# A change to a kernel

A Trainium2 kernel in raw Bass. Each change is traced through the code before it is run; then its result is given, and at the end why.

## The inputs

The reference program's inputs, by name, type and shape:

~~~text
x: float32 [16, 64, 256]
ctx_768: float32 [16, 1024, 192]
L0_xattn_Wq: float32 [256, 256]
L0_xattn_bq: float32 [256]
L0_xattn_Wk: float32 [256, 192]
L0_xattn_bk: float32 [256]
L0_xattn_Wv: float32 [256, 192]
L0_xattn_bv: float32 [256]
L0_attn_w_qkv: float32 [256, 768]
L0_attn_ln_w: float32 [256]
L0_attn_w_proj: float32 [256, 256]
L0_ffn_gate_w: float32 [8, 256]
L0_ffn_w1: float32 [8, 256, 704]
L0_ffn_w2: float32 [8, 704, 256]
L0_ffn_w3: float32 [8, 256, 704]
L0_ffn_sw1: float32 [256, 384]
L0_ffn_sw2: float32 [384, 256]
L0_ffn_sw3: float32 [256, 384]
L1_xattn_Wq: float32 [256, 256]
L1_xattn_bq: float32 [256]
L1_xattn_Wkv: float32 [512, 192]
L1_xattn_bkv: float32 [512]
L1_xattn_Wo: float32 [256, 256]
L1_xattn_bo: float32 [256]
L1_attn_attention_mask: int32 [4, 512]
L1_attn_ln_attn_g: float32 [256]
L1_attn_ln_attn_b: float32 [256]
L1_attn_Wq: float32 [256, 256]
L1_attn_bq: float32 [256]
L1_attn_Wk: float32 [256, 256]
L1_attn_bk: float32 [256]
L1_attn_Wv: float32 [256, 256]
L1_attn_bv: float32 [256]
L1_attn_ln_conv_g: float32 [256]
L1_attn_ln_conv_b: float32 [256]
L1_attn_conv_w: float32 [256, 64, 4]
L1_attn_conv_b: float32 [256]
L1_attn_ln_boom_g: float32 [256]
L1_attn_ln_boom_b: float32 [256]
L1_attn_Wb: float32 [1024, 256]
L1_attn_bb: float32 [1024]
L1_attn_Wu: float32 [256, 1024]
L1_attn_bu: float32 [256]
L1_ffn_router_W: float32 [256, 8]
L1_ffn_router_b: float32 [8]
L1_ffn_W1: float32 [8, 256, 1024]
L1_ffn_b1: float32 [8, 1024]
L1_ffn_W2: float32 [8, 1024, 256]
L1_ffn_b2: float32 [8, 256]
L2_xattn_Wq: float32 [256, 512]
L2_xattn_Wk: float32 [192, 512]
L2_xattn_Wv: float32 [192, 512]
L2_xattn_Wo: float32 [512, 256]
L2_xattn_bo: float32 [256]
L2_attn_theta_log: float32 [128]
L2_attn_nu_log: float32 [128]
L2_attn_gamma_log: float32 [128]
L2_attn_B_re: float32 [128, 256]
L2_attn_B_im: float32 [128, 256]
L2_attn_C_re: float32 [256, 128]
L2_attn_C_im: float32 [256, 128]
L2_attn_D: float32 [256]
L2_ffn_Wg: float32 [256, 8]
L2_ffn_bg: float32 [8]
L2_ffn_W1: float32 [8, 256, 1024]
L2_ffn_W2: float32 [8, 256, 1024]
L2_ffn_W3: float32 [8, 1024, 256]
L3_xattn_Wq: float32 [256, 512]
L3_xattn_Wk: float32 [192, 512]
L3_xattn_Wv: float32 [192, 512]
L3_xattn_Wo: float32 [512, 256]
L3_xattn_bo: float32 [256]
L3_attn_in_proj_w: float32 [256, 1024]
L3_attn_conv_w: float32 [512, 1, 3]
L3_attn_conv_b: float32 [512]
L3_attn_x_proj_w: float32 [512, 544]
L3_attn_dt_proj_w: float32 [512, 512]
L3_attn_dt_proj_b: float32 [512]
L3_attn_out_proj_w: float32 [512, 256]
L3_attn_A_log: float32 [512, 16]
L3_attn_D_param: float32 [512]
L3_ffn_k0: bool [512, 1024]
L3_ffn_k1: bool [1024, 1024]
L3_ffn_k2: bool [1024, 256]
L3_ffn_s0: float32 []
L3_ffn_s1: float32 []
L3_ffn_s2: float32 []
~~~

## The kernel

This version passes the check below. Parts that the changes do not touch are left out, as marked.

~~~python
import concourse.bass as bass
from concourse import mybir
from contextlib import ExitStack
F32 = mybir.dt.float32
F32R = mybir.dt.float32r
U8 = mybir.dt.uint8
I32 = mybir.dt.int32
ALU = mybir.AluOpType
ACT = mybir.ActivationFunctionType
AX = mybir.AxisListType
P = 128
B, S, D = 16, 64, 256
T = B * S
NT = T // P
DC = D // P
SK, CC = 1024, 192
C1 = CC - P
KT = SK // P
HALF = 512
HT = NT // 2
EPS = 1e-5
# ... lines 22 to 32 stand in the diff
        self.gathered = [nc.alloc_semaphore(f"rows_gathered_{n}") for n in range(len(LANDINGS))]
# ... lines 34 to 38 left out
        self.slots_gathered = [nc.alloc_semaphore(f"slots_gathered_{n}") for n in range(len(LANDINGS))]
        self.slots_gathered_early = [nc.alloc_semaphore(f"early_slots_gathered_{n}") for n in range(2)]
        self.far = nc.alloc_semaphore("weights_of_later_stages")
# ... lines 42 to 51 left out
        for to, source in loads:
# ... lines 53 to 57 left out
class Stage:
    def __init__(self, chip):
        self.chip, self.nc = chip, chip.nc
        self.mine = list(chip.sets[chip.stages % 2])
        self.other = chip.sets[(chip.stages + 1) % 2]
        self.first = chip.stages == 0
        chip.stages += 1
        self.stack = ExitStack()
# ... lines 66 to 70 left out
    def sbuf(self, *shape, dtype=F32):
        self.chip.names = n = self.chip.names + 1
        return self.stack.enter_context(self.nc.sbuf_tensor(f"buf{n}", list(shape), dtype))
    def psum(self, *shape):
        self.chip.names = n = self.chip.names + 1
        return self.stack.enter_context(self.nc.psum_tensor(f"acc{n}", list(shape), F32))
    def sems(self, n):
        return [self.mine.pop() for _ in range(n)]
# ... lines 79 to 81 left out
        return self.stack.enter_context(self.nc.Block(no_gpsimd_drain=True))
# ... lines 83 to 87 left out
class Chain:
    def __init__(self, eng, sem, base=0):
        self.eng, self.sem, self.base, self.n = eng, sem, base, 0
    def link(self, ins):
        self.n += 1
        ins.then_inc(self.sem, 1)
        self.eng.wait_ge(self.sem, self.base + self.n)
class Statistics:
    def __init__(self, chip, st, src, twice=False, ahead=False):
        self.src, self.twice, self.n, self.ahead = src, twice, chip.norm, ahead
        self.measured, self.rooted = st.sems(2)
        self.raw = st.sbuf(P, NT, 6)
    def tile(self, dve, j):
        n = self.n
        if self.ahead and j == NT - 1:
            return
        dve.bn_stats(self.raw[:, j, :], self.src[:, j, :]).then_inc(self.measured, 1)
        dve.wait_ge(self.measured, 2 * j + 1)
        dve.bn_aggr(n.mv[:, j, :], self.raw[:, j, :]).then_inc(self.measured, 1)
# ... lines 107 to 115 left out
        c.link(dve.scalar_tensor_tensor(out=n.shift[:, :], in0=n.mv[:, :, 0], scalar=-1.0, in1=n.rstd[:, :],
                                        op0=ALU.mult, op1=ALU.mult))
# ... lines 118 to 123 left out
    def root(self, act):
        n = self.n
        if self.ahead:
            act.wait_ge(self.measured, 2)
            act.activation(n.std[:, 0:1], n.mv[:, 0, 1:2], ACT.Sqrt, bias=n.eps[:, 0:1])
            return
        act.wait_ge(self.measured, 2 * NT)
        act.activation(n.std[:, :], n.mv[:, :, 1], ACT.Sqrt, bias=n.eps[:, 0:1]).then_inc(self.rooted, 1)
        if self.twice:
            act.wait_ge(self.measured, 2 * NT + 3)
            act.activation(n.std[:, :], n.var[:, :], ACT.Sqrt, bias=n.eps[:, 0:1]).then_inc(self.rooted, 1)
class Ahead:
    def __init__(self, chip, st, statistics, keep, tiles):
        self.chip, self.statistics, self.keep, self.tiles = chip, statistics, keep, tiles
        self.links = 0
        self.rooted, self.inverted, self.normed, self.turned = st.sems(4)
        chip.normed_tiles = tiles
    def normalise(self, pool, tiles):
        n, s, at = self.chip.norm, self.statistics, slice(tiles.start, tiles.stop)
        pool.wait_ge(s.measured, 2 * tiles.stop)
        c = Chain(pool, self.rooted, self.links)
        c.link(pool.tensor_scalar(n.spread[:, at], n.mv[:, at, 1], EPS, None, ALU.add))
        c.link(pool.tensor_tensor(n.rstd[:, at], n.spread[:, at], n.minus_half[:, at], ALU.pow))
        self.links += c.n
        for j in tiles:
            pool.tensor_scalar(self.keep[:, j, :], s.src[:, j, :], n.mv[:, j, 0:1], n.rstd[:, j:j + 1],
                               ALU.subtract, ALU.mult).then_inc(self.normed, 1)
    def wait_normed(self, eng):
        eng.wait_ge(self.normed, self.tiles)
    def root(self, act, j):
        n = self.chip.norm
        act.wait_ge(self.statistics.measured, 2 * j + 2)
        act.activation(n.std[:, j:j + 1], n.mv[:, j, 1:2], ACT.Sqrt, bias=n.eps[:, 0:1]).then_inc(self.rooted, 1)
# ... lines 157 to 160 left out
    def scale(self, pool):
        n, s = self.chip.norm, self.statistics
        for j in range(self.tiles):
            pool.wait_ge(self.inverted, j + 1)
            pool.tensor_scalar(self.keep[:, j, :], s.src[:, j, :], n.mv[:, j, 0:1], n.rstd[:, j:j + 1],
                               ALU.subtract, ALU.mult).then_inc(self.normed, 1)
# ... lines 167 to 172 left out
    def copy(self, act, acc, dst, gain=None):
        act.wait_ge(self.turned, 1)
        for c in range(DC):
            if gain is None:
# ... lines 177 to 182 stand in the diff
        self.spread, self.minus_half = sb(P, NT), sb(P, NT)
        self.var, self.std, self.rstd, self.shift, self.rstd2, self.shift2 = (sb(P, NT) for _ in range(6))
def idle_products(chip, pe, acc, n):
    for _ in range(n):
# ... lines 187 to 192 stand in the diff
    def wait(self, eng, h):
        if not self.first:
# ... lines 195 to 201 left out
def normed_jobs(chip, src, keep, dst, ident, jobs, loads=(), gain=None, twice=False, sets=(), setup=None, early=None,
                at=None, then=None, nbanks=4, also=None, stats=None, own=None, each_half=None, rest_at=None, ahead=None, both=False):
# ... lines 204 to 213 stand in the diff
        done = {"act": act_done, "dve": dve_done, "steps": steps, "act_steps": act_steps}
        early, then, at = early or {}, then or {}, at or {}
        statistics = Statistics(chip, st, stats, ahead=ahead is not None) if stats is not None else None
        next_norm = Ahead(chip, st, statistics, ahead, NT - 1) if ahead is not None else None
# ... lines 218 to 226 stand in the diff
                for c in range(DC):
                    ins = pe.transpose(turned[c][j // HT][:, tile(j % HT)], keep[:, j, tile(c)], ident[:, :])
# ... lines 229 to 237 left out
        for _, _, _, on, _ in jobs:
            counts[on] += 1
            turn.append(counts[on])
        if rest_at is None:
            rest_at = next((i for i, job in enumerate(jobs) if job[0]), len(jobs))
        block = st.block()
        def to(c, h):
# ... lines 245 to 253 left out
        def _(sync):
            st.clear_other_set(sync)
            chip.load_far(sync, loads)
            if also is not None:
# ... lines 258 to 266 stand in the diff
                dve.wait_ge(last_rooted, 1)
                dve.reciprocal(rstd[:, first:NT], n.std[:, first:NT]).then_inc(last_measured, 1)
                dve.wait_ge(last_measured, 3)
            for j in by_vector:
                dve.tensor_scalar(keep[:, j, :], src[:, j, :], n.mv[:, j, 0:1], rstd[:, j:j + 1],
                                  ALU.subtract, ALU.mult).then_inc(dve_normed, 1)
            for buffer, value in sets:
                dve.memset(buffer, value).then_inc(cleared, 1)
            if "dve" in early:
                early["dve"](dve)
            if first and both:
                dve.wait_ge(features_turned, HT)
                dve.tensor_copy(to(1, 1), source(1, 1)).then_inc(dve_copied, 1)
            for h in range(0 if first else 2):
                dve.wait_ge(features_turned, 4 * h + 4)
                if gain is None:
                    dve.tensor_copy(to(1, h), source(1, h)).then_inc(dve_copied, 1)
                else:
                    dve.tensor_scalar(to(1, h), source(1, h), gain[:, 0, 1:2], gain[:, 1, 1:2], ALU.mult, ALU.add
# ... lines 286 to 296 stand in the diff
                if on == "dve":
                    dve.wait_ge(filled, i + 1)
                    write(dve, banks[i % nbanks][rows(r), 0:w]).then_inc(dve_done, 1)
# ... lines 300 to 303 left out
            if statistics:
# ... lines 305 to 316 stand in the diff
                    copy_by_act(act, c, 1).then_inc(act_copied, 1)
            for h in range(0 if first else 2):
                act.wait_ge(features_turned, 4 * h + 4)
# ... lines 320 to 329 stand in the diff
                if on == "act":
                    act.wait_ge(filled, i + 1)
                    write(act, banks[i % nbanks][rows(r), 0:w]).then_inc(act_done, 1)
            if "act" in then:
                then["act"](act, done)
            if next_norm:
                next_norm.wait_normed(act)
# ... lines 337 to 372 left out
def matmul_jobs(chip, jobs, loads, setup=None, nbanks=6, then=None, stats=None, twice=False, ahead=(), also=None, first=None,
                between=None):
    nc = chip.nc
    with Stage(chip) as st:
        banks = [st.psum(P, HALF) for _ in range(nbanks)]
        loaded, prepared, filled, act_done, dve_done, steps, act_steps, pool_steps = st.sems(8)
# ... lines 379 to 381 left out
        for _, _, on, _ in jobs:
            counts[on] += 1
            turn.append(counts[on])
        statistics = Statistics(chip, st, stats, twice=twice) if stats is not None else None
# ... lines 386 to 462 left out
def halves(h):
    return slice(h * HALF, (h + 1) * HALF)
# ... lines 465 to 468 left out
    def __init__(self, chip, sb, w):
        self.chip = chip
        self.par, self.restart = sb(P, 3), sb(P, S)
        self.tmp, self.scratch = sb(P, 8), sb(P, 2, S)
        self.cos, self.sin = sb(P, S + 1), sb(P, S + 1)
        self.drive_cos, self.drive_sin, self.minus_cos, self.minus_sin = (sb(P, S) for _ in range(4))
        self.loads = [(self.par[:, n:n + 1], w["L2_attn_" + x]) for n, x in enumerate(("theta_log", "nu_log", "gamma_log"))
                      ] + [(self.restart[:, :], w["L2_attn_restart"].partition_broadcast(P))]
        self.theta, self.rate, self.gamma, self.size = (self.tmp[:, n:n + 1] for n in range(4))
        self.steps = 0
    def exponents(self, act):
        chip, par = self.chip, self.par
# ... lines 481 to 484 left out
        act.activation(self.size, self.rate, ACT.Exp, scale=-1.0).then_inc(chip.lam_ready, 1)
# ... lines 486 to 530 left out
        sb = buffers(chip, es)
# ... lines 532 to 534 left out
        back = [sb(P, T) for _ in range(4)]
# ... lines 536 to 609 left out
    views, at = [], 0
# ... lines 611 to 623 left out
    def sb(*shape, dtype=F32):
        chip.names = n = chip.names + 1
        return es.enter_context(chip.nc.sbuf_tensor(f"buf{n}", list(shape), dtype))
    return sb
def tile(j):
    return slice(j * P, (j + 1) * P)
# ... lines 630 to 632 left out
def binary_mlp(chip, X, xn, xnT, ident, w, front, ahead):
    F = 1024
# ... lines 635 to 637 left out
        sb = buffers(chip, es)
# ... lines 639 to 766 left out
def conv_pool_mlp(chip, X, xn, xnT, ident, w, front, ahead):
    K, F = 4, 1024
# ... lines 769 to 772 left out
        sb = buffers(chip, es)
# ... lines 774 to 908 left out
        normed_jobs(chip, H, xn, aT, ident, [], gain=gains[:, 1], stats=H, ahead=xn, own=pooled,
                    then={"act": lambda act, done: work["act"](act)})
        g = sb(P, FC, T)
        jobs = []
# ... lines 913 to 917 left out
        normed_jobs(chip, H, xn, aT, ident, jobs, gain=gains[:, 2], rest_at=2)
        jobs = []
# ... lines 920 to 926 left out
        matmul_jobs(chip, jobs, [], stats=X, ahead=ahead)
E = 8
def peeled(eng, n, first=1, last=0):
# ... lines 930 to 937 left out
    jobs = []
# ... lines 939 to 944 left out
    normed_jobs(chip, X, xn, xnT, ident, jobs, loads=loads, both=True, then={"dve": lambda dve, done: chip.wait_far(dve)})
class Choice:
    def __init__(self, sb, logits, K):
        self.logits, self.K = logits, K
        self.by_expert, self.all_by_expert, self.upto = sb(P, K, E, NT), sb(P, E, NT), sb(P, E, NT)
        self.picks = self.by_expert[:, :, :, :].rearrange("p k e j -> p k j e")
        self.both = self.all_by_expert[:, :, :].rearrange("p e j -> p j e")
        self.hit, self.rest, self.ex, self.place = (sb(P, NT, E) for _ in range(4))
        self.part, self.top, self.best = sb(P, K, NT, E), sb(P, NT), sb(P, NT)
# ... lines 954 to 993 left out
    def shift(self, dve):
# ... lines 995 to 998 left out
    def weigh(self, c, dve, scale, over_all):
        K = self.K
# ... lines 1001 to 1012 left out
TILES = 26
def routing_tables(sb, w, first_rows=False):
# ... lines 1015 to 1019 left out
def routed_experts(chip, X, xn, xnT, ident, logits, K, tables, width, gated, loads_of, ahead, shared=None):
    nc = chip.nc
    by_products = shared is None
    bias = not gated
# ... lines 1024 to 1027 left out
    with ExitStack() as es:
        sb = buffers(chip, es)
        choice = Choice(sb, logits, K)
        tiles, base, grid = sb(P, E), sb(P, E), sb(P, TILES * E)
        behind, lower, tile_rows, descending, ascending, restart = (tables[n] for n in (
            "behind", "lower", "tile_rows", "descending", "ascending", "restart"))
        ones, tile_expert, half = sb(P, P), sb(P, TILES), sb(1, 2)
        expert_int, rounds_int = sb(1, TILES, dtype=I32), sb(1, 2, dtype=I32)
        row, scale = sb(P, K, NT), sb(P, K, NT)
        row_int = sb(P, K, NT, dtype=I32)
        def place(c, dve, pos, count):
            g = grid[:, 0:E * E].rearrange("p (a b) -> p a b", b=E)
            square = [P, E, E]
            c.link(dve.tensor_tensor(g, count.unsqueeze(2).broadcast_to(square),
                                     tile_rows[:, 0:E].unsqueeze(1).broadcast_to(square), ALU.is_gt))
            c.link(dve.tensor_reduce(tiles[:, :], g, AX.X, ALU.add))
# ... lines 1044 to 1061 left out
        with Stage(chip) as st:
# ... lines 1063 to 1065 left out
            rows_in = [st.sbuf(P, D) for _ in range(2)]
# ... lines 1067 to 1073 stand in the diff
            acc_down = [st.psum(P, D) for _ in range(2)]
            acc_turn = st.psum(P, DC, P)
            acc_route = st.psum(P, HALF)
            acc_pos, acc_count = acc_route[:, 0:NT * E], acc_route[:, NT * E:NT * E + E]
            up_in, down_in, row_in, written = st.sems(2), st.sems(2), st.sems(2), st.sems(2)
            steps, ranked, numbered, placed, tabled, shifted, exp_done = st.sems(7)
            scattered, gathered = chip.scattered, chip.gathered
            sent, layer = chip.moved * NT * 16, chip.routed
            chip.moved += K
            chip.routed += 1
            (padded, turned, taken_ready, up_filled, silu_done, hid_ready, down_filled, given_ready,
             rest_filled, rest_done, first_added, added, earlier_written, all_written) = st.sems(14)
            n_up, n_down = (UP, 2 if last < P else 1) if gated else (UP, 2)
            if shared:
# ... lines 1088 to 1094 stand in the diff
            def rounds_of(eng):
# ... lines 1096 to 1100 left out
            def wait_past(eng, sem, value):
# ... lines 1102 to 1151 left out
            def _(pool):
                pool.wait_ge(chip.rows_cleared, 32)
                pool.wait_ge(placed, 1)
                for j in range(NT):
                    for k in range(K):
                        pool.indirect_dma_start(chip.sent_rows, bass.IndirectOffsetOnAxis(row_int[:, k, j:j + 1], axis=0),
                                                xn[:, j, :], None).then_inc(scattered, 16)
# ... lines 1159 to 1170 stand in the diff
            def _(pe):
# ... lines 1172 to 1235 left out
                for i in rounds(pe, count):
                    for x in range(2):
# ... lines 1238 to 1241 left out
                            take(1, 0, 1)
# ... lines 1243 to 1250 stand in the diff
                    act.wait_ge(turned, n + 1)
                    wait_past(act, up_filled, (n - 1) * M)
                    act.copy(taken[x][:, :, :], acc_turn[:, :, :]).then_inc(taken_ready, 1)
# ... lines 1254 to 1265 left out
                for i in rounds(act, count):
                    for x in range(2):
# ... lines 1268 to 1281 left out
                        if gated:
                            act.wait_ge(down_filled, n + 1)
                            wait_past(act, written[x], i * 16)
                            act.copy(given[x][:, :], acc_down[x][:, :]).then_inc(given_ready, 1)
                        act.wait_ge(given_ready, n + 1)
                        act.dma_start(chip.done[bass.ds(n, 1)].rearrange("o p d -> (o p) d"), given[x][:, :]
                                      ).then_inc(written[x], 16)
# ... lines 1289 to 1295 stand in the diff
# ... lines 1296 to 1322 left out
                if shared:
                    for n in range(3, 4 * MS, 2):
                        combine(n)
                    for j in range(NT):
                        dve.wait_ge(rest_filled, 4 * MS + j + 1)
                        dve.tensor_tensor(X[:, j, :], X[:, j, :], acc_up[j % RING][:, 0:D], ALU.add
                                          ).then_inc(rest_done, 1)
# ... lines 1330 to 1335 stand in the diff
                for i in rounds(dve, count):
                    for x in range(2):
# ... lines 1338 to 1344 left out
                        else:
# ... lines 1346 to 1348 left out
                            dve.tensor_tensor(given[x][:, :], acc_down[x][:, :], b_dn[x][:, :], ALU.add
                                              ).then_inc(given_ready, 1)
                if K == 2:
# ... lines 1352 to 1369 stand in the diff
# ... lines 1370 to 1375 left out
        sb = buffers(chip, es)
# ... lines 1377 to 1395 left out
        sb = buffers(chip, es)
# ... lines 1397 to 1409 left out
class FirstExperts:
    HID = 1024
    def __init__(self, chip, sb, w):
        self.chip, self.w = chip, w
        self.W1, self.W2 = ([sb(P, DC, self.HID) for _ in range(2)] for _ in range(2))
        self.W3 = [sb(P, self.HID // P, D) for _ in range(2)]
# ... lines 1416 to 1420 left out
def capacity_experts(chip, X, xn, xnT, ident, w, front, ahead):
# ... lines 1422 to 1427 left out
    K = 2
    RING = 4
    with ExitStack() as es:
        sb = buffers(chip, es)
        gate, gb = front
        logits = sb(P, NT, E)
        choice = Choice(sb, logits, K)
        spill = sb(P, NT, E)
        behind, ones, firsts = sb(P, P), sb(P, P), sb(P, 3 * E)
        descending, restart = sb(P, E), sb(P, E * NT)
        row, scale = sb(P, K, NT), sb(P, K, NT)
        to_int, from_int = sb(P, K, NT, dtype=I32), sb(P, K, NT, dtype=I32)
        first_rows = sb(P, 2, CAP)
        gate_products(chip, X, xn, xnT, ident, gate, gb, logits,
                      [(behind[:, :], w["behind"]), (firsts[:, :], w["firsts"].partition_broadcast(P)),
# ... lines 1443 to 1458 left out
        with Stage(chip) as st:
# ... lines 1460 to 1462 left out
# ... lines 1463 to 1469 stand in the diff
            acc_turn = st.psum(P, DC, HALF // 2)
            acc_back = st.psum(HC, 2, D)
            acc_pos = st.psum(P, HALF)[:, 0:NT * E]
            up_in, down_in, row_in, written, written_early = (st.sems(2) for _ in range(5))
# ... lines 1474 to 1480 stand in the diff
# ... lines 1481 to 1505 left out
            def _(pool):
                pool.wait_ge(chip.slots_cleared, 48)
                pool.wait_ge(placed, 1)
                for j in range(NT):
# ... lines 1510 to 1512 left out
                    if j % 2:
                        pool.wait_ge(scattered, 16 * K * (j + 1))
                pool.wait_ge(found, 1)
                for k in (1, 0):
                    for x in range(2):
                        if k:
                            pool.wait_ge(written_early[x], (E - x) // 2 * 16)
# ... lines 1520 to 1526 stand in the diff
            def _(pe):
# ... lines 1528 to 1558 left out
                for e in range(E):
# ... lines 1560 to 1584 left out
                    for c in range(DC):
                        for k in range(M):
                            if c == 0:
                                pe.wait_ge(hid_ready, e * M + k + 1)
                            ins = pe.matmul(acc_down[:, c, 0:CAP], W3[x][:, k, tile(c)], hid[:, k, :],
# ... lines 1590 to 1597 stand in the diff
                    act.wait_ge(turned, e + 1)
                    if e >= 2:
                        act.wait_ge(up_filled, (e - 1) * M)
                    act.copy(taken[e % 2][:, :, :], acc_turn[:, :, 0:CAP]).then_inc(taken_ready, 1)
# ... lines 1602 to 1609 left out
                for e in range(E):
                    for m in range(M):
# ... lines 1612 to 1615 left out
                        act.activation(sil[:, n % RING, :], acc_up[n % RING][:, 0, 0:CAP], ACT.Silu).then_inc(silu_done, 1)
# ... lines 1617 to 1621 left out
                    if e:
# ... lines 1623 to 1629 stand in the diff
                    dve.wait_ge(turned_back, e + 1)
                    if e >= 2:
# ... lines 1632 to 1651 stand in the diff
                choice.count_up(dve, restart[:, :]).then_inc(ranked, 1)
# ... lines 1653 to 1655 left out
                dve.tensor_copy(to_int[:, :, :], row[:, :, :]).then_inc(placed, 1)
# ... lines 1657 to 1668 left out
                dve.wait_ge(has_row_ready, 2 * NT)
# ... lines 1670 to 1675 stand in the diff
                    for m in range(M):
                        n = e * M + m
                        dve.wait_ge(silu_done, n + 1)
                        dve.tensor_tensor(hid[:, m, :], sil[:, n % RING, :], acc_up[n % RING][:, 1, 0:CAP], ALU.mult
                                          ).then_inc(hid_ready, 1)
# ... lines 1681 to 1689 stand in the diff
def one_head_xattn(chip, X, xn, xnT, ident, w, front, ahead):
    nc = chip.nc
    PAIRS, RING = NT, 4
    Wq, bq = front
    with ExitStack() as es:
        sb = buffers(chip, es)
# ... lines 1696 to 1720 left out
        jobs = []
# ... lines 1722 to 1726 left out
        normed_jobs(chip, X, xn, xnT, ident, jobs, also=load_pairs(1), loads=chip.phases.loads,
                    then={"dve": lambda dve, done: chip.wait_far(dve)})
        jobs = []
# ... lines 1730 to 1736 left out
        matmul_jobs(chip, jobs, [], first=chip.phases.exponents,
                    then={"pool": lambda pool, done: chip.phases.angle(pool)}, also=load_pairs(2))
# ... lines 1739 to 1872 left out
                def scale(p):
                    v = slice(p, p + 1)
                    dve.reciprocal(inverse[:, v], total[:, v]).then_inc(inverse_ready, 1)
                    dve.wait_ge(inverse_ready, p + 1)
                    dve.wait_ge(mixed_filled, p + 1)
                    if p:
                        dve.wait_ge(mixed_turned, p)
                    dve.tensor_scalar(mixed[:, :], acc_o, inverse[:, v], None, ALU.mult).then_inc(mixed_ready, 1)
                def add(p):
                    dve.wait_ge(y_filled, p + 1)
                    dve.tensor_tensor(X[:, p, :], X[:, p, :], acc_y[:, 0:D], ALU.add).then_inc(added, 1)
                    dve.wait_ge(added, p + 1)
                    statistics.tile(dve, p)
# ... lines 1886 to 1902 left out
        statistics = Statistics(chip, st, X)
# ... lines 1904 to 1936 left out
def attend_eight(chip, X, xn, xnT, q0, q1, Wv0, Wv1, Wo, bias, first, w, ident, ahead):
    nc = chip.nc
    HEADS = 8
    PAIRS = B * 2
# ... lines 1941 to 1960 left out
        statistics = Statistics(chip, st, X, ahead=True)
        next_norm = Ahead(chip, st, statistics, xn, NT - 1)
# ... lines 1963 to 2176 left out
            def add(g):
                if g == 0:
                    dve.wait_ge(biased, 1)
                dve.wait_ge(y_filled, g + 1)
                dve.tensor_tensor(X[:, g, :], X[:, g, :], acc_y, ALU.add).then_inc(added, 1)
                dve.wait_ge(added, g + 1)
                statistics.tile(dve, g)
# ... lines 2184 to 2199 left out
def eight_head_xattn(chip, X, xn, xnT, ident, w, Wq, ahead):
    HEADS, DH = 8, 64
    INNER = HEADS * DH
    MC = INNER // P
    with ExitStack() as es:
        sb = buffers(chip, es)
        q0, q1 = sb(P, B, HEADS, S), sb(P, B, HEADS, S)
        Wv0, Wv1, Wo, bias = sb(P, MC, P), sb(P, MC, P), sb(P, MC, D), sb(P, D)
# ... lines 2208 to 2256 left out
    HT = KT // 2
    with ExitStack() as es:
        sb = buffers(chip, es)
# ... lines 2260 to 2262 left out
        Wo, bias, bk, bv = sb(P, DC, D), sb(P, D), sb(P, DC), sb(P, DC)
        own, shift = sb(P, 2 * DH), sb(P, DC, 2)
# ... lines 2265 to 2273 left out
        jobs = []
# ... lines 2275 to 2537 left out
                def add(g):
                    if g == 0:
                        dve.wait_ge(biased, 1)
                    dve.wait_ge(y_filled, g + 1)
                    dve.tensor_tensor(X[:, g, :], X[:, g, :], acc_y, ALU.add).then_inc(added, 1)
                    dve.wait_ge(added, g + 1)
                    statistics.tile(dve, g)
# ... lines 2545 to 2570 left out
        sb = buffers(chip, es)
# ... lines 2572 to 2899 left out
        jobs = []
# ... lines 2901 to 2910 left out
        matmul_jobs(chip, jobs, [], stats=X, ahead=ahead,
                    between={1 + n: first_signs(n % DC, n // DC) for n in range(4)})
# ... lines 2913 to 2915 left out
def local_attention(chip, X, xn, xnT, ident, w, W, ahead):
    nc = chip.nc
    DH = 16
    GROUPS = NT
    with ExitStack() as es:
        sb = buffers(chip, es)
# ... lines 2922 to 2924 left out
        late = []
        with ExitStack() as inner:
# ... lines 2927 to 2963 left out
            def root(act, done):
                act.wait_ge(done["steps"], 4 * NT + 2)
                act.activation(std[:, :], ms[:, :], ACT.Sqrt).then_inc(done["act_steps"], 1)
# ... lines 2967 to 2975 left out
            for c in range(DC):
                chip.names += 1
                late.append(es.enter_context(nc.psum_tensor(f"acc{chip.names}", [P, HALF], F32)))
# ... lines 2979 to 3019 left out
        with Stage(chip) as st:
# ... lines 3021 to 3151 left out
            def _(dve):
# ... lines 3153 to 3162 left out
                def normalise(g):
                    t, n = blocks(probs[g % 3]), total[g % 2]
                    dve.wait_ge(exp_done, g + 1)
                    dve.tensor_reduce(n[:, :], t, AX.X, ALU.add).then_inc(summed, 1)
                    dve.wait_ge(summed, g + 1)
                    dve.reciprocal(n[:, :], n[:, :]).then_inc(inverted, 1)
                    dve.wait_ge(inverted, g + 1)
                    dve.tensor_tensor(t, t, n[:, :].unsqueeze(2).broadcast_to([P, 16, S]), ALU.mult).then_inc(normed, 1)
                def add(g):
                    dve.wait_ge(y_filled, g + 1)
                    dve.tensor_tensor(X[:, g, :], X[:, g, :], acc_y[:, 0:D], ALU.add).then_inc(added, 1)
                    dve.wait_ge(added, g + 1)
                    statistics.tile(dve, g)
# ... lines 3176 to 3183 left out
def program(nc, w, out, stages):
    chip = Chip(nc)
    with ExitStack() as es:
        X = es.enter_context(nc.sbuf_tensor("x_tokens", [P, NT, D], F32))
        xn = es.enter_context(nc.sbuf_tensor("xn_tokens", [P, NT, D], F32))
        xnT = es.enter_context(nc.sbuf_tensor("xn_features", [P, DC, T], F32))
        ident = es.enter_context(nc.sbuf_tensor("identity", [P, P], F32))
        zeros = chip.zeros = es.enter_context(nc.sbuf_tensor("zeros", [P, D], F32))
        chip.sent_rows = nc.dram_tensor("rows_sent", [TILES * P, D], F32, kind="Internal").ap()
        chip.done_rows = nc.dram_tensor("rows_done", [TILES * P, D], F32, kind="Internal").ap()
        slots = E * int(T / E * 1.25)
        chip.slots_sent = nc.dram_tensor("slots_sent", [slots + E * T, D], F32, kind="Internal").ap()
        chip.slots_done = nc.dram_tensor("slots_done", [slots + 1, D], F32, kind="Internal").ap()
# ... lines 3197 to 3202 stand in the diff
            own = {k[len(prefix):]: v for k, v in w.items() if k.startswith(prefix)}
            return {**own, "ctx": w["ctx"], "ctxT": w["ctxT"], "x": w["x"], "identity": w["identity"]}
        fronts = [FRONTS[s](chip, sub(s + "_")) for s in stages] + [((), [])]
        chip.first_loads = fronts[0][1]
        chip.ident = ident
        chip.out = out
# ... lines 3209 to 3356 left out
~~~

## The check

Each version is built for the chip and then run in the instruction-level simulator with its race detector on. The run must end, and the outputs must be finite and agree with the reference within bounds. A version can fail by a data race, a semaphore race, a deadlock, NaN or inf, wrong values, a read of memory that it has not written, or a refusal by the build. The simulator fills memory that was never written with NaN and refuses most reads of bytes that still belong to an earlier tile.

## Change 1, to the kernel above

~~~diff
--- before.py
+++ after.py
@@ -22,11 +22,12 @@
 LANDINGS = ((0, 1), (2, 3), (4, 5), (6,), (7,))
 LANDING = [n for n, tiles in enumerate(LANDINGS) for _ in tiles]
 class Chip:
-    SEMS = 32
+    SEMS = 36
     def __init__(self, nc):
         self.nc = nc
         self.sets = [[nc.alloc_semaphore(f"stage_{s}_{n}") for n in range(self.SEMS)] for s in range(2)]
         self.stages = self.names = self.normed_tiles = 0
+        self.late = None
         self.folded = nc.alloc_semaphore("residual_folded")
         self.rows_cleared = nc.alloc_semaphore("rows_cleared")
         self.scattered = nc.alloc_semaphore("rows_scattered")
@@ -177,6 +178,86 @@
                 act.copy(dst[:, c, halves(0)], acc(c))
             else:
                 act.activation(dst[:, c, halves(0)], acc(c), ACT.Identity, bias=gain[:, 1, c:c + 1], scale=gain[:, 0, c:c + 1])
+class FirstHalf:
+    def __init__(self, chip, st, statistics, keep, dst, banks):
+        self.chip, self.statistics, self.keep, self.dst, self.banks = chip, statistics, keep, dst, banks
+        self.scaled, self.by_act, self.by_dve, self.turned = st.sems(4)
+        chip.normed_tiles = HT
+    def scale(self, dve, x):
+        n, at = self.chip.norm, slice(2 * x, 2 * x + 2)
+        dve.wait_ge(self.statistics.rooted, x + 1)
+        c = Chain(dve, self.scaled, 2 * x)
+        c.link(dve.reciprocal(n.rstd[:, at], n.std[:, at]))
+        c.link(dve.scalar_tensor_tensor(out=n.shift[:, at], in0=n.mv[:, at, 0], scalar=-1.0, in1=n.rstd[:, at],
+                                        op0=ALU.mult, op1=ALU.mult))
+    def on_vector(self, dve, measure):
+        n, src = self.chip.norm, self.statistics.src
+        for j in range(HT - 1):
+            measure(j)
+        self.scale(dve, 0)
+        measure(HT - 1)
+        self.scale(dve, 1)
+        dve.tensor_scalar(self.keep[:, 2, :], src[:, 2, :], n.mv[:, 2, 0:1], n.rstd[:, 2:3], ALU.subtract, ALU.mult
+                          ).then_inc(self.by_dve, 1)
+        dve.wait_ge(self.turned, 1)
+        dve.tensor_copy(self.dst[:, 1, halves(0)], self.banks[1])
+    def on_scalar(self, act):
+        n, src = self.chip.norm, self.statistics.src
+        def root(x):
+            at = slice(2 * x, 2 * x + 2)
+            act.wait_ge(self.statistics.measured, 4 * x + 4)
+            act.activation(n.std[:, at], n.mv[:, at, 1], ACT.Sqrt, bias=n.eps[:, 0:1]).then_inc(self.statistics.rooted, 1)
+        def normalise(j):
+            act.activation(self.keep[:, j, :], src[:, j, :], ACT.Identity, bias=n.shift[:, j:j + 1], scale=n.rstd[:, j:j + 1]
+                           ).then_inc(self.by_act, 1)
+        root(0)
+        act.wait_ge(self.scaled, 2)
+        normalise(0)
+        normalise(1)
+        root(1)
+        act.wait_ge(self.scaled, 4)
+        normalise(3)
+        act.wait_ge(self.turned, 1)
+        act.copy(self.dst[:, 0, halves(0)], self.banks[0])
+    def on_tensor(self, pe):
+        for j, sem, value in ((0, self.by_act, 1), (1, self.by_act, 2), (2, self.by_dve, 1), (3, self.by_act, 3)):
+            pe.wait_ge(sem, value)
+            for c in range(DC):
+                ins = pe.transpose(self.banks[c][:, tile(j)], self.keep[:, j, tile(c)], self.chip.ident[:, :])
+        ins.then_inc(self.turned, 1)
+class LateRows:
+    def __init__(self, chip, landed):
+        self.chip, self.landed = chip, landed
+    def one_tile(self, dve, c, X, j):
+        chip, n = self.chip, self.chip.norm
+        dve.wait_ge(*self.landed(j))
+        c.link(dve.scalar_tensor_tensor(out=X[:, j, :], in0=chip.late_rows[:, j - HT, :], scalar=chip.late_scale[:, j - HT:j - HT + 1],
+                                        in1=X[:, j, :], op0=ALU.mult, op1=ALU.add))
+        c.link(dve.bn_stats(n.raw[:, :], X[:, j, :]))
+        c.link(dve.bn_aggr(n.mv[:, j, :], n.raw[:, :]))
+    def scale(self, dve, c, at):
+        n = self.chip.norm
+        c.link(dve.reciprocal(n.rstd[:, at], n.std[:, at]))
+        c.link(dve.scalar_tensor_tensor(out=n.shift[:, at], in0=n.mv[:, at, 0], scalar=-1.0, in1=n.rstd[:, at],
+                                        op0=ALU.mult, op1=ALU.mult))
+    def on_vector(self, dve, X, measured, rooted):
+        c = Chain(dve, measured)
+        for j in range(HT, NT - 1):
+            self.one_tile(dve, c, X, j)
+        dve.wait_ge(rooted, 1)
+        self.scale(dve, c, slice(HT, HT + 2))
+        self.one_tile(dve, c, X, NT - 1)
+        dve.wait_ge(rooted, 2)
+        self.scale(dve, c, slice(HT + 2, NT))
+    def on_scalar(self, act, measured, rooted, normalise):
+        n = self.chip.norm
+        for x, roots_at, scaled_at, tiles in ((0, 6, 11, (4, 5)), (1, 14, 16, (7,))):
+            at = slice(HT + 2 * x, HT + 2 * x + 2)
+            act.wait_ge(measured, roots_at)
+            act.activation(n.std[:, at], n.mv[:, at, 1], ACT.Sqrt, bias=n.eps[:, 0:1]).then_inc(rooted, 1)
+            act.wait_ge(measured, scaled_at)
+            for j in tiles:
+                normalise(j)
 class Norm:
     def __init__(self, sb):
         self.mv, self.eps, self.raw = sb(P, NT, 2), sb(P, 1), sb(P, 6)
@@ -187,6 +268,8 @@
         pe.matmul(acc[:, 0:D], chip.ident[:, :], chip.zeros[:, :], start=True, stop=True)
 BY_SCALAR = (1, 4, 6)
 BY_VECTOR = (0, 2, 3, 5, 7)
+LATE_BY_SCALAR = (4, 5, 7)
+LATE_BY_VECTOR = (6,)
 class Features:
     def __init__(self, first, both, dve_copied, act_copied):
         self.first, self.both, self.dve_copied, self.act_copied = first, both, dve_copied, act_copied
@@ -204,10 +287,15 @@
     nc = chip.nc
     n = chip.norm
     first, chip.normed_tiles = chip.normed_tiles, 0
+    late, chip.late = chip.late, None
     rstd, shift = (n.rstd2, n.shift2) if twice else (n.rstd, n.shift)
-    by_scalar, by_vector = ((), tuple(range(first, NT))) if first else (BY_SCALAR, BY_VECTOR)
+    by_scalar, by_vector = BY_SCALAR, BY_VECTOR
+    if late:
+        by_scalar, by_vector, both, nbanks = LATE_BY_SCALAR, LATE_BY_VECTOR, True, nbanks + DC
+    elif first:
+        by_scalar, by_vector = (), tuple(range(first, NT))
     with Stage(chip) as st:
-        turned = [[st.psum(P, HALF) for h in range(2)] for c in range(DC)]
+        turned = [[None if late and h == 0 else st.psum(P, HALF) for h in range(2)] for c in range(DC)]
         banks = [st.psum(P, HALF) for _ in range(nbanks)]
         (cleared, dve_normed, act_normed, features_turned, dve_copied, act_copied, prepared, filled, act_done, dve_done,
          steps, act_steps, last_measured, last_rooted) = st.sems(14)
@@ -218,9 +306,7 @@
         features = Features(first, both, dve_copied, act_copied)
         def turn_tiles(pe, tiles):
             for j in tiles:
-                if first and j >= first:
-                    pe.wait_ge(dve_normed, j - first + 1)
-                elif j in by_scalar:
+                if j in by_scalar:
                     pe.wait_ge(act_normed, by_scalar.index(j) + 1)
                 elif j in by_vector:
                     pe.wait_ge(dve_normed, by_vector.index(j) + 1)
@@ -258,9 +344,18 @@
                 also(sync)
             if "sync" in work:
                 work["sync"](sync)
+        def prepare(dve):
+            chain = Chain(dve, steps)
+            setup(dve, chain)
+            chain.link(dve.engine_nop())
+            dve.sem_inc(prepared, 1)
         @block.vector
         def _(dve):
-            if first:
+            if late:
+                if setup is not None:
+                    prepare(dve)
+                late.on_vector(dve, src, last_measured, last_rooted)
+            elif first:
                 dve.bn_stats(n.raw[:, :], src[:, NT - 1, :]).then_inc(last_measured, 1)
                 dve.wait_ge(last_measured, 1)
                 dve.bn_aggr(n.mv[:, NT - 1, :], n.raw[:, :]).then_inc(last_measured, 1)
@@ -286,11 +381,8 @@
                                       ).then_inc(dve_copied, 1)
                 if each_half is not None:
                     each_half(dve, h, turned, dve_copied, act_copied)
-            if setup is not None:
-                chain = Chain(dve, steps)
-                setup(dve, chain)
-                chain.link(dve.engine_nop())
-                dve.sem_inc(prepared, 1)
+            if setup is not None and not late:
+                prepare(dve)
             for i, (half, pairs, (r, w), on, write) in enumerate(jobs):
                 if i in at.get("dve", {}):
                     at["dve"][i](dve, done)
@@ -305,12 +397,17 @@
                 statistics.close(dve)
         @block.scalar
         def _(act):
-            if first:
-                act.wait_ge(last_measured, 2)
-                act.activation(n.std[:, first:NT], n.mv[:, first:NT, 1], ACT.Sqrt, bias=n.eps[:, 0:1]).then_inc(last_rooted, 1)
-            for j in by_scalar:
+            def normalise(j):
                 act.activation(keep[:, j, :], src[:, j, :], ACT.Identity, bias=shift[:, j:j + 1], scale=rstd[:, j:j + 1]
                                ).then_inc(act_normed, 1)
+            if late:
+                late.on_scalar(act, last_measured, last_rooted, normalise)
+            else:
+                if first:
+                    act.wait_ge(last_measured, 2)
+                    act.activation(n.std[:, first:NT], n.mv[:, first:NT, 1], ACT.Sqrt, bias=n.eps[:, 0:1]).then_inc(last_rooted, 1)
+                for j in by_scalar:
+                    normalise(j)
             def last_half():
                 act.wait_ge(features_turned, HT)
                 for c in range(1 if both else DC):
@@ -320,10 +417,10 @@
                 copy_by_act(act, 0, h).then_inc(act_copied, 1)
             if "act" in early:
                 early["act"](act)
-            if first and not jobs:
+            if first and not jobs or late:
                 last_half()
             for i, (half, pairs, (r, w), on, write) in enumerate(jobs):
-                if first and i == rest_at:
+                if first and not late and i == rest_at:
                     last_half()
                 if i in at.get("act", {}):
                     at["act"][i](act, done)
@@ -1067,7 +1164,7 @@
             taken = [st.sbuf(P, DC, P) for _ in range(2)]
             sil, hid = st.sbuf(P, RING, P), st.sbuf(P, M, P)
             given = [st.sbuf(P, D) for _ in range(2)]
-            back = st.sbuf(P, NT, K, D)
+            back, back_early = st.sbuf(P, HT, D), st.sbuf(P, NT, D) if K == 2 else None
             if by_products:
                 has_row, has_row_ready = st.sbuf(P, NT, P), st.sem()
             acc_up = [st.psum(P, HALF) for _ in range(RING)]
@@ -1088,7 +1185,11 @@
                 s1, s3, s2, hid_s = shared
                 MS = s2.shape[1]
                 gate_s = st.sbuf(P, RING, HALF)
-            statistics = Statistics(chip, st, X)
+            statistics = Statistics(chip, st, X, ahead=True)
+            next_norm = FirstHalf(chip, st, statistics, xn, xnT, [a[:, :] for a in acc_up[0:DC]])
+            def landed(j):
+                return gathered[LANDING[j]], 16 * len(LANDINGS[LANDING[j]]) * (layer + 1)
+            chip.late = LateRows(chip, landed)
             block = st.block()
             def up(x, u, m):
                 return acc_up[(x * M + m) % RING][:, u * P:(u + 1) * P]
@@ -1159,12 +1260,13 @@
                 if K == 2:
                     pool.wait_ge(earlier_written, 2)
                     for j in range(NT):
-                        pool.indirect_dma_start(back[:, j, 1, :], None, chip.done_rows,
+                        pool.indirect_dma_start(back_early[:, j, :], None, chip.done_rows,
                                                 bass.IndirectOffsetOnAxis(row_int[:, 1, j:j + 1], axis=0)
                                                 ).then_inc(chip.gathered_early[j // 4], 16)
                 pool.wait_ge(all_written, 1)
                 for j in range(NT):
-                    pool.indirect_dma_start(back[:, j, 0, :], None, chip.done_rows,
+                    to = back[:, j, :] if j < HT else chip.late_rows[:, j - HT, :]
+                    pool.indirect_dma_start(to, None, chip.done_rows,
                                             bass.IndirectOffsetOnAxis(row_int[:, 0, j:j + 1], axis=0)
                                             ).then_inc(gathered[LANDING[j]], 16)
             @block.tensor
@@ -1243,8 +1345,9 @@
                         else:
                             take(n + 1, i + x, 1 - x)
                             down_products(n, i, x)
-                pe.wait_ge(added, NT - 2)
-                idle_products(chip, pe, acc_down[0], 6)
+                pe.wait_ge(added, 2)
+                idle_products(chip, pe, acc_down[0], 5)
+                next_norm.on_tensor(pe)
             @block.scalar
             def _(act):
                 def take_out(n, x):
@@ -1289,7 +1392,7 @@
                 for x in range(2):
                     act.wait_ge(written[x], count * 16)
                 act.sem_inc(all_written, 1)
-                statistics.root(act)
+                next_norm.on_scalar(act)
             @block.vector
             def _(dve):
                 def combine(n):
@@ -1330,6 +1433,7 @@
                     dve.wait_ge(rest_done, 2 * MS + NT)
                 dve.wait_ge(exp_done, 1)
                 choice.weigh(c, dve, scale, True)
+                c.link(dve.tensor_copy(chip.late_scale[:, :], scale[:, 0, HT:NT]))
                 dve.wait_ge(tabled, 1)
                 silu_before = 2 * MS if shared else 0
                 count = rounds_of(dve)
@@ -1352,18 +1456,16 @@
                     for j in range(NT):
                         if j % 4 == 0:
                             dve.wait_ge(chip.gathered_early[j // 4], 64)
-                        dve.scalar_tensor_tensor(out=X[:, j, :], in0=back[:, j, 1, :], scalar=scale[:, 1, j:j + 1],
+                        dve.scalar_tensor_tensor(out=X[:, j, :], in0=back_early[:, j, :], scalar=scale[:, 1, j:j + 1],
                                                  in1=X[:, j, :], op0=ALU.mult, op1=ALU.add).then_inc(first_added, 1)
                     dve.wait_ge(first_added, NT)
-                for j in range(NT):
-                    g = LANDING[j]
-                    if j == LANDINGS[g][0]:
-                        dve.wait_ge(gathered[g], 16 * len(LANDINGS[g]) * (layer + 1))
-                    dve.scalar_tensor_tensor(out=X[:, j, :], in0=back[:, j, 0, :], scalar=scale[:, 0, j:j + 1],
+                def measure(j):
+                    dve.wait_ge(*landed(j))
+                    dve.scalar_tensor_tensor(out=X[:, j, :], in0=back[:, j, :], scalar=scale[:, 0, j:j + 1],
                                              in1=X[:, j, :], op0=ALU.mult, op1=ALU.add).then_inc(added, 1)
                     dve.wait_ge(added, j + 1)
                     statistics.tile(dve, j)
-                statistics.close(dve)
+                next_norm.on_vector(dve, measure)
 SHARED = 384
 def shared_and_routed_front(chip, w):
     gate, s1, s3, s2 = front_views(chip, (DC, E), (DC, SHARED), (DC, SHARED), (SHARED // P, D))
@@ -1463,7 +1565,7 @@
             sil, hid = st.sbuf(P, RING, CAP), st.sbuf(P, M, CAP)
             out = st.sbuf(P, DC, CAP)
             given = [st.sbuf(HC, 2, D) for _ in range(2)]
-            back = st.sbuf(P, NT, K, D)
+            back, back_early = st.sbuf(P, HT, D), st.sbuf(P, NT, D)
             has_row, has_row_ready = [st.sbuf(P, NT, CAP) for _ in range(2)], st.sem()
             acc_up = [st.psum(P, 2, HALF // 2) for _ in range(RING)]
             acc_down = st.psum(P, DC, HALF // 2)
@@ -1474,7 +1576,11 @@
             scattered, gathered = chip.slots_scattered, chip.slots_gathered
             (turned, taken_ready, up_filled, silu_done, hid_ready, down_filled, out_ready, turned_back, given_ready,
              added, steps, ranked, numbered, placed, found, shifted, exp_done) = st.sems(17)
-            statistics = Statistics(chip, st, X)
+            statistics = Statistics(chip, st, X, ahead=True)
+            next_norm = FirstHalf(chip, st, statistics, xn, xnT, [a.rearrange("p u r -> p (u r)") for a in acc_up[0:DC]])
+            def landed(j):
+                return gathered[LANDING[j]], 16 * len(LANDINGS[LANDING[j]])
+            chip.late = LateRows(chip, landed)
             sent = chip.slots_sent[0:SLOTS].rearrange("(e s p) d -> e p s d", s=2, p=HC)
             done = chip.slots_done[0:SLOTS].rearrange("(e s p) d -> e p s d", s=2, p=HC)
             early = chip.slots_early[0:SLOTS - CAP].rearrange("(e s p) d -> e p s d", s=2, p=HC)
@@ -1520,7 +1626,8 @@
                         else:
                             pool.wait_ge(written[x], E // 2 * 16)
                     for j in range(NT):
-                        pool.indirect_dma_start(back[:, j, k, :], None, (chip.slots_done, chip.slots_early)[k],
+                        to = back_early[:, j, :] if k else back[:, j, :] if j < HT else chip.late_rows[:, j - HT, :]
+                        pool.indirect_dma_start(to, None, (chip.slots_done, chip.slots_early)[k],
                                                 bass.IndirectOffsetOnAxis(from_int[:, k, j:j + 1], axis=0)
                                                 ).then_inc(chip.slots_gathered_early[j // 4] if k else gathered[LANDING[j]], 16)
             @block.tensor
@@ -1590,8 +1697,9 @@
                                             start=(k == 0), stop=(k == M - 1))
                     ins.then_inc(down_filled, 1)
                 give(E - 1)
-                pe.wait_ge(added, 2 * NT - 4)
-                idle_products(chip, pe, acc_up[0][:, 0, :], 7)
+                pe.wait_ge(added, NT + 2)
+                idle_products(chip, pe, acc_up[DC][:, 0, :], 5)
+                next_norm.on_tensor(pe)
             @block.scalar
             def _(act):
                 def take_out(e):
@@ -1623,7 +1731,7 @@
                         act.wait_ge(turned_back, e)
                     act.copy(out[:, :, :], acc_down[:, :, 0:CAP]).then_inc(out_ready, 1)
                 put_out(E - 1)
-                statistics.root(act)
+                next_norm.on_scalar(act)
             @block.vector
             def _(dve):
                 def give_out(e):
@@ -1632,20 +1740,19 @@
                         dve.wait_ge(written[e % 2], e // 2 * 16)
                         dve.wait_ge(written_early[e % 2], e // 2 * 16)
                     dve.tensor_copy(given[e % 2][:, :, :], acc_back[:, :, :]).then_inc(given_ready, 1)
-                def add(k):
+                def add_early():
                     for j in range(NT):
-                        g = LANDING[j]
-                        if k and j % 4 == 0:
+                        if j % 4 == 0:
                             dve.wait_ge(chip.slots_gathered_early[j // 4], 64)
-                        if k == 0 and j == LANDINGS[g][0]:
-                            dve.wait_ge(gathered[g], 16 * len(LANDINGS[g]))
-                        if k == 0:
-                            dve.wait_ge(added, j + 1)
-                        dve.scalar_tensor_tensor(out=X[:, j, :], in0=back[:, j, k, :], scalar=scale[:, k, j:j + 1],
+                        dve.scalar_tensor_tensor(out=X[:, j, :], in0=back_early[:, j, :], scalar=scale[:, 1, j:j + 1],
                                                  in1=X[:, j, :], op0=ALU.mult, op1=ALU.add).then_inc(added, 1)
-                        if k == 0:
-                            dve.wait_ge(added, NT + j + 1)
-                            statistics.tile(dve, j)
+                def measure(j):
+                    dve.wait_ge(*landed(j))
+                    dve.wait_ge(added, NT + j)
+                    dve.scalar_tensor_tensor(out=X[:, j, :], in0=back[:, j, :], scalar=scale[:, 0, j:j + 1],
+                                             in1=X[:, j, :], op0=ALU.mult, op1=ALU.add).then_inc(added, 1)
+                    dve.wait_ge(added, NT + j + 1)
+                    statistics.tile(dve, j)
                 c = Chain(dve, steps)
                 c.link(dve.memset(ones[:, :], 1.0))
                 choice.choose(c, dve, descending[:, :])
@@ -1670,6 +1777,7 @@
                 find(c, dve).then_inc(found, 1)
                 dve.wait_ge(exp_done, 1)
                 choice.weigh(c, dve, scale, False)
+                c.link(dve.tensor_copy(chip.late_scale[:, :], scale[:, 0, HT:NT]))
                 for e in range(E):
                     if e:
                         dve.wait_ge(down_filled, e)
@@ -1681,9 +1789,8 @@
                         if e and m == 2:
                             give_out(e - 1)
                 give_out(E - 1)
-                for k in (1, 0):
-                    add(k)
-                statistics.close(dve)
+                add_early()
+                next_norm.on_vector(dve, measure)
 def one_head_xattn_front(chip, w):
     Wq, bq = front_views(chip, (DC, D), (DC,))
     return (Wq, bq), [(Wq[:, :, :], w["Wq"]), (bq, w["bq"])]
@@ -3197,6 +3304,8 @@
         chip.slots_early = nc.dram_tensor("slots_early", [slots - slots // E + 1, D], F32, kind="Internal").ap()
         chip.sent, chip.done = (r.rearrange("(n p) d -> n p d", p=P) for r in (chip.sent_rows, chip.done_rows))
         chip.norm = Norm(buffers(chip, es))
+        chip.late_rows = es.enter_context(nc.sbuf_tensor("late_rows", [P, HT, D], F32))
+        chip.late_scale = es.enter_context(nc.sbuf_tensor("late_scale", [P, HT], F32))
         chip.phases = Phases(chip, buffers(chip, es), w)
         chip.front = es.enter_context(nc.sbuf_tensor("first_weights", [P, FRONT], F32))
         def sub(prefix):
~~~

### Trace

1. The hunks in order.
 - `SEMS` 32 to 36; `chip.late`.
 - New classes `FirstHalf` (4 semaphores; writes `xn` tiles 0 to 3 and `xnT` half 0 through two PSUM banks) and `LateRows` (adds and measures tiles 4 to 7 in the next stage).
 - `LATE_BY_SCALAR`, `LATE_BY_VECTOR`.
 - `normed_jobs`: takes `chip.late`, drops the two half-0 `turned` banks, adds `DC` job banks, forces `both`, moves `setup` forward and copies the last half before the jobs.
 - `routed_experts`: `back` shrinks to `HT`, `back_early` appears, late gathers go to `chip.late_rows`, the scalar, vector and tensor tails change, and `late_scale` is copied.
 - `capacity_experts`: the same, with `add` split.
 - `program`: `late_rows` [P, 4, 256] and `late_scale` [P, 4].

2. Semaphores. Routed: `st.sems(2)` four times is 8, then 7 and 14, `has_row_ready` 1 and `Statistics` 2, which is 32; `FirstHalf` brings 36, exactly `SEMS`. Capacity: 10 + 17 + 1 + 2 + 4 = 34. Any unprinted draw fitted the old 32, and each stage grows by at most 4, so the pop always finds one. The sets themselves add 8 to the chip's semaphores; their total cannot be formed.

3. `FirstHalf` counts. `statistics.tile` leaves `measured` at 2, 4, 6, 8 after tiles 0 to 3; its early return only concerns j = 7. Scalar `root(0)` waits 4 and `root(1)` waits 8. The vector queue runs measure 0, 1, 2, then `scale(0)` waiting `rooted` 1, measure 3, `scale(1)` waiting `rooted` 2. Scalar waits `scaled` 2 before tiles 0 and 1, then `root(1)`. Can these circle? `root(0)` needs only measure 1, `scale(0)` needs only `root(0)`, and `root(1)` needs measure 3, which follows `scale(0)`. No cycle. `Chain(dve, self.scaled, 2 * x)` waits 1, 2, then 3, 4, matching the scalar waits 2 and 4.

4. Same-engine reads on VectorE. The Trainium skill's VectorE page warns that the drain does not make a read-after-write safe. Is `mv` safe in `scale`? `rooted` 1 follows `measured` 4, and `rooted` 2 follows 8, so each `bn_aggr` read there has completed. `rstd` is linked before `shift`, and the `tensor_scalar` on tile 2 follows `scaled` 4. X tile 2 follows `dve.wait_ge(added, j + 1)`. Closed.

5. Tensor tail. PE takes tile 0 at `by_act` 1, tile 1 at 2, tile 2 at `by_dve` 1, tile 3 at `by_act` 3; scalar increments in the order 0, 1, 3. `turned` rides the last transpose, and matmuls complete in program order on the TensorE page. Scalar then reads bank 0 and vector bank 1: distinct banks. Do older reads of `acc_up[0:2]` overlap? PE passes `added` 2 only after the written rows were gathered back, which is after the experts' hidden products. Idle products use `acc_down[0]` in routed and `acc_up[2]` in capacity, away from the banks being turned. The transposes do not accumulate onto one another. No conflict.

6. Overwriting `xn` and `xnT`. Scatters read `xn[:, j, :]`; the rows they send are needed before the last expert results exist, and the gathers into `back` follow those results. PE's reads of `xn` and `xnT` precede its down products in queue order. ACT's first write to `xn` is behind `scaled` 2, hence behind gathered rows. The printed chain orders them.

7. Capacity counts. `add_early` raises `added` to 8. `measure(0)` waits 8 + 0, increments to 9 and waits 9; `measure(3)` waits 11, then 12. PE waits `NT + 2` = 10. `landed(0)` and `landed(1)` want 32, as do 2 and 3; 6 and 7 want 16. In routed the factor `layer + 1` keeps the counts cumulative. These semaphores belong to the chip, not to a cleared stage set, so waiting on them one stage later is sound.

8. `LateRows`. Three links per tile: after tiles 4, 5, 6 `measured` is 3, 6, 9. `roots_at` 6 starts the first root; vector waits `rooted` 1, and two scale links give 11 = `scaled_at`. Tile 7 gives 14, the second root follows, and scale gives 16. Scalar normalises 4 and 5 at 11, and 7 at 16; vector then does tile 6. `turn_tiles` maps 4, 5, 7 to `act_normed` 1, 2, 3 and 6 to `dve_normed` 1. `n.raw` is reused only after a linked `bn_aggr`. All agree.

9. `normed_jobs` banks. `turned` keeps 2 banks and jobs get 4 + 2 = 6 by default: 8 in all, as before. `turned[c][0]` is `None`; the printed readers of half 0 run under `range(0 if first else 2)`, and `first` is 4, so they are skipped. Some tensor lines are left out.

10. Can PE hang in the new order? Scalar and vector now wait `features_turned` 4 before draining any job, so PE must reach `rest_at` without needing a freed bank. Six banks allow six half-0 jobs. A consumer with eight such jobs would stop, but the stage order and most job lists are left out. Where half-0 jobs number six or fewer, the added `DC` banks cover them.

11. The late gathers cross the stage's end. Their destinations `chip.late_rows` are persistent and `LateRows` waits on `gathered` before the read. Their offsets `row_int` and `from_int` belong to the layer's stack, which closes. Could a next-layer load overwrite offsets still being read? The GPSIMD and DMA pages place descriptor generation on Pool cores at issue, but `no_gpsimd_drain=True` weakens the claim that the block's end covers it. The first writer of those bytes in the next layer is not printed. This stays open, as a possible race rather than a found one.

12. `late_scale`. `c.link(dve.tensor_copy(...))` follows `choice.weigh(c, ...)`, which is handed the chain; the copy is itself waited for. Columns `HT:NT` hold tiles 4 to 7, read as `j - HT`. Correct.

13. Operands and space. `a.rearrange` on a PSUM tensor merges adjacent dims 2 × 256 into 512, contiguous; slices such as `tile(3)` stay within. For K = 2, `back` goes from 16 KiB to 4 + 8 KiB, offsetting the 4 KiB of `late_rows`; other layers grow by 4112 bytes and their totals cannot be formed.

14. Weighing. No printed line gives a certain fault; every count closes. The riskiest new access is the gather into `chip.late_rows` across stages: its data is closed by `dve.wait_ge(*self.landed(j))`, while the lifetime of its offsets rests on lines not shown. A race there ranks first among the risks, then a hang in a job list too long for six banks. The forecast is a pass, with moderate confidence.

Verdict before the run: it passes the check (chance of passing: 60 in 100).

### Result

The version failed with a data race.

~~~text
RaceCondition: Single-core race (core 0)
WRITE(buf204) without proper synchronization with prior op READ(buf171) that updates rows_gathered_2 to 16, but this WRITE only waited on rows_gathered_2 >= 0. The current op is SDMA packets on HWDGE queue of SP (qSPDynamicHW) engines 0,1,2,3,4,5,6,7,8,9,10,11,12,13,14,15 (#197 on engine 0).
Prior Instruction I-2854 :  PL DMACopy out=[dt.float32@late_rows_set:[[1024, 128], [1, 256]]] in=[dt.float32@rows_done_set:[[256, 3328], [1, 256]], dt.int32@buf171_set+4:[[16, 128], [1, 1]], R[Pool_last_index_2852]] queue=qPoolDynamic mode=Copy oob_is_err=True cce_op=AluOpType.bypass single_packet=False ant_dge_precooked=False  update:S[rows_gathered_2]+=16
Current Instruction I-3733 :  SP DMACopy out=[dt.float32@buf204_set:[[256, 128], [1, 256]]] in=[dt.float32@in_L1_xattn_Wv_set:[[256, 128], [1, 256]]] queue=qSPDynamicHW mode=Copy oob_is_err=True cce_op=AluOpType.bypass single_packet=False ant_dge_precooked=True  update:S[weights_of_later_stages]+=16
~~~

## Trying a fix

Step 11 names this fault: buf171 is `row_int`, still read by I-2854, a late gather updating rows_gathered_2, when I-3733 loads Wv into buf204 over its bytes. Late offsets, `from_int` included, need storage outliving the layer; waiting in SP would undo the overlap.

~~~diff
--- before.py
+++ after.py
@@ -1132,5 +1132,5 @@
         expert_int, rounds_int = sb(1, TILES, dtype=I32), sb(1, 2, dtype=I32)
         row, scale = sb(P, K, NT), sb(P, K, NT)
-        row_int = sb(P, K, NT, dtype=I32)
+        row_int = chip.late_index[:, 0:K, :]
         def place(c, dve, pos, count):
             g = grid[:, 0:E * E].rearrange("p (a b) -> p a b", b=E)
@@ -1539,5 +1539,5 @@
         descending, restart = sb(P, E), sb(P, E * NT)
         row, scale = sb(P, K, NT), sb(P, K, NT)
-        to_int, from_int = sb(P, K, NT, dtype=I32), sb(P, K, NT, dtype=I32)
+        to_int, from_int = sb(P, K, NT, dtype=I32), chip.late_index
         first_rows = sb(P, 2, CAP)
         gate_products(chip, X, xn, xnT, ident, gate, gb, logits,
@@ -3307,4 +3307,5 @@
         chip.late_rows = es.enter_context(nc.sbuf_tensor("late_rows", [P, HT, D], F32))
         chip.late_scale = es.enter_context(nc.sbuf_tensor("late_scale", [P, HT], F32))
+        chip.late_index = es.enter_context(nc.sbuf_tensor("late_index", [P, 2, NT], I32))
         chip.phases = Phases(chip, buffers(chip, es), w)
         chip.front = es.enter_context(nc.sbuf_tensor("first_weights", [P, FRONT], F32))
~~~

The offsets now sit in `late_index`, which no later weight load can reuse. Its next writer is the vector engine in another expert layer, after `LateRows` has waited for every late gather. The cost is 64 bytes per partition, partly returned by the dropped buffers. The remaining risks are a left-out use of `row_int` that needs a tensor handle, and a hidden hang over six banks or a second race. A pass is likelier than not. Chance of passing: 77 in 100.

The patched version passed the check.

The run confirms that offsets in `late_index` clear the race, and the bank and job lines left alone let every job list end; it was not run on a chip. The patch cures the fault and gives up only some storage. `from_int` was moved in the same run, so its own race is not proven. "waiting in SP would undo the overlap" goes too far: it would hold SP's loads back, not put the vector waits back. That the vector engine is the next writer of `late_index` rests on left-out lines.

## Why change 1 failed

The rule comes from the race message: where no GpSimd drain comes between, as here with `no_gpsimd_drain=True`, the offset read of an indirect DMA stays open to a writer that is not ordered after that DMA's semaphore increment, so such a writer may not reuse the bytes of the offsets. Before the change the vector loop waited for all five landings before the stage ended, and only then did the layer's stack close.

Harm on a chip is unclear: the Trainium skill's DMA page has Q7 cores compute descriptors, and a load that landed before they had read the offsets would misdirect the gather.

The trace in hindsight. Step 11 reached the right buffer and then left it open: "The first writer of those bytes in the next layer is not printed." That writer's name was not needed. `row_int` is on the layer's `es`, the printed waits for landings 2 to 4 are now on the next stage's vector queue, and `chip.load_far(sync, loads)` runs on SP after `st.clear_other_set(sync)` with no printed wait on `gathered`. On the printed lines nothing orders such a load into freed bytes with the read.

Descriptor generation on Pool cores at issue does not fix when the offsets are last read; the sign of landed data is the full completion increment. Step 14 then put a pass above an unclosed lifetime. Step 13 also overstates one size: in a routed layer with `K` equal to 1, `back` shrinks from 8 KiB to 4 KiB, so such a layer grows by 16 bytes and not by 4112. Step 7 settles that the counts survive across stages, not that the operands do.

Step 10's conditional hang did not occur: the patched version keeps those bank and job lines.

To carry over. When a change moves the wait for an indirect DMA into a later stage, check that nothing writes the bytes of its offset buffer, or of its destination, without being ordered after the DMA's full completion increment. A load that another queue makes into storage freed at the end of a layer is one such writer.
